# A change to a kernel

A Trainium2 kernel in Tile for eight cores. Each change is traced through the code before it is run; then its result is given, and at the end why.

## The inputs

From the reference program:

~~~python
kernel_name = 'mk_macaron_d1_jaxref_r8_1e8380'
~~~

The reference program's inputs, by name, type and shape, before any split over the cores:

~~~text
L0_attn_x: bfloat16 [32, 256, 128]
L0_attn_in_w1: bfloat16 [512, 128]
L0_attn_conv_w1: bfloat16 [256, 1, 4]
L0_attn_conv_b1: bfloat16 [256]
L0_attn_xp_w1: bfloat16 [40, 256]
L0_attn_dtp_w1: bfloat16 [256, 8]
L0_attn_dtp_b1: bfloat16 [256]
L0_attn_A_log1: bfloat16 [256, 16]
L0_attn_Dvec1: bfloat16 [256]
L0_attn_out_w1: bfloat16 [128, 256]
L0_attn_in_w2: bfloat16 [512, 128]
L0_attn_conv_w2: bfloat16 [256, 1, 4]
L0_attn_conv_b2: bfloat16 [256]
L0_attn_xp_w2: bfloat16 [40, 256]
L0_attn_dtp_w2: bfloat16 [256, 8]
L0_attn_dtp_b2: bfloat16 [256]
L0_attn_A_log2: bfloat16 [256, 16]
L0_attn_Dvec2: bfloat16 [256]
L0_attn_out_w2: bfloat16 [128, 256]
L0_ffn_gate_w: bfloat16 [8, 128]
L0_ffn_wg: bfloat16 [8, 512, 128]
L0_ffn_wu: bfloat16 [8, 512, 128]
L0_ffn_wd: bfloat16 [8, 128, 512]
~~~

## The kernel

This version passes the check below.

~~~python
import numpy as np
from concourse import mybir
import concourse.bass as bass
AF = mybir.ActivationFunctionType
ALU = mybir.AluOpType
AX = mybir.AxisListType
BF = mybir.dt.bfloat16
F32 = mybir.dt.float32
NB, L, H = 4, 256, 128
E, I = 8, 512
DI, NS, K = 256, 16, 4
P = 128
def input_shard_spec():
    return {"L0_attn_x": (("core_a", "core_b", "hbm"), None, None)}
def kernel(tc, ins, outs):
    nc = tc.nc
    V, S, G, T = nc.vector, nc.scalar, nc.gpsimd, nc.tensor
    x_in = ins["L0_attn_x"]
    out = outs[0]
    ident_d = nc.inline_tensor(np.eye(P, dtype=np.float32), name="ident_c")
    anti_d = nc.inline_tensor(np.ascontiguousarray(np.eye(P, dtype=np.float32)[::-1]), name="anti_c")
    from contextlib import ExitStack
    es = ExitStack()
    cp = es.enter_context(tc.sbuf_pool(name="const", bufs=1))
    wp = es.enter_context(tc.sbuf_pool(name="work", bufs=2))
    pp = es.enter_context(tc.psum_pool(name="ps", bufs=2))
    dp = es.enter_context(tc.tile_pool(name="dram", bufs=2, space=bass.MemoryType.DRAM))
    ph = {}
    def psum(shape, dt=F32):
        return pp.tile(shape, dt, name="mm", tag="mm")
    identf = cp.tile([P, P], F32, name="identf")
    antif = cp.tile([P, P], F32, name="antif")
    ident = cp.tile([P, P], BF, name="ident")
    anti = cp.tile([P, P], BF, name="anti")
    nc.sync.dma_start(out=identf[:], in_=ident_d[:, :])
    nc.scalar.dma_start(out=antif[:], in_=anti_d[:, :])
    V.tensor_copy(ident[:], identf[:])
    V.tensor_copy(anti[:], antif[:])
    ones1 = cp.tile([P, 1], F32, name="ones1")
    V.memset(ones1[:], 1.0)
    mhalf = cp.tile([P, 4], F32, name="mhalf")
    V.memset(mhalf[:], -0.5)
    sel_d = nc.inline_tensor(np.repeat(np.eye(8, dtype=np.float32)[:, :, None], P, axis=2), name="sel_c")
    sel = cp.tile([8, 8, P], BF, name="sel")
    x_sb = []
    for b in range(NB):
        xb = cp.tile([P, 2, H], BF, name=f"xb{b}")
        xf = cp.tile([P, 2, H], F32, name=f"xf{b}")
        nc.sync.dma_start(out=xb[:], in_=x_in[b].rearrange("(p k) h -> p k h", k=2))
        V.tensor_copy(xf[:], xb[:])
        x_sb.append(xf)
    gate_n = cp.tile([E, H], BF, name="gate_n")
    nc.sync.dma_start(out=gate_n[:], in_=ins["L0_ffn_gate_w"][:, :])
    gateT = cp.tile([H, E], BF, name="gateT")
    tp = psum([P, 1024], BF)
    T.transpose(tp[:, :E], gate_n[:], ident[:E, :E])
    V.tensor_copy(gateT[:], tp[:, :E])
    wgT = cp.tile([H, E, I], BF, name="wgT")
    wuT = cp.tile([H, E, I], BF, name="wuT")
    wdT = cp.tile([P, E, 4, H], BF, name="wdT")
    def load_expert(e):
        wgn = ph['w'].tile([P, 4, H], BF, name="wgn", bufs=3)
        wun = ph['w'].tile([P, 4, H], BF, name="wun", bufs=3)
        wdn = ph['w'].tile([H, I], BF, name="wdn", bufs=3)
        nc.sync.dma_start(out=wgn[:], in_=ins["L0_ffn_wg"][e].rearrange("(p c) h -> p c h", c=4))
        nc.scalar.dma_start(out=wun[:], in_=ins["L0_ffn_wu"][e].rearrange("(p c) h -> p c h", c=4))
        nc.sync.dma_start(out=wdn[:], in_=ins["L0_ffn_wd"][e])
        t1 = psum([P, 1024], BF)
        for c in range(4):
            T.transpose(t1[:, c * P:(c + 1) * P], wgn[:, c], ident[:])
        for c in range(4):
            T.transpose(t1[:, 512 + c * P:512 + (c + 1) * P], wun[:, c], ident[:])
        V.tensor_copy(wgT[:, e], t1[:, :512])
        S.copy(wuT[:, e], t1[:, 512:])
        t2 = psum([P, 1024], BF)
        wv = wdn[:].rearrange("h (p c) -> h c p", c=4)
        for c in range(4):
            T.transpose(t2[:, c * P:(c + 1) * P], wv[:, c], ident[:])
        V.tensor_copy(wdT[:, e], t2[:, :512].rearrange("p (c h) -> p c h", c=4))
    M = []
    def load_mamba(s):
        m = {}
        inw = ph['w'].tile([P, 4, H], BF, name="inw")
        nc.sync.dma_start(out=inw[:], in_=ins["L0_attn_in_w" + s].rearrange("(c p) h -> p c h", p=P))
        small = ph['w'].tile([P, 2, 31], BF, name="small")
        for (nm, lo, w) in (("conv_w", 0, 4), ("conv_b", 4, 1), ("dtp_w", 5, 8), ("dtp_b", 13, 1),
                            ("A_log", 14, 16), ("Dvec", 30, 1)):
            a = ins["L0_attn_" + nm + s]
            src = a.rearrange("(c p) -> p c", p=P).unsqueeze(2) if len(a.shape) == 1 else (
                a.rearrange("(c p) o k -> p c (o k)", p=P) if len(a.shape) == 3 else a.rearrange("(c p) k -> p c k", p=P))
            nc.scalar.dma_start(out=small[:, :, lo:lo + w], in_=src, allow_slow_non_contiguous=True)
        smf = cp.tile([P, 2, 31], F32, name="smf" + s)
        V.tensor_copy(smf[:], small[:])
        m["sm"] = smf
        A = cp.tile([P, 2, NS], F32, name="A" + s)
        S.activation(A[:], smf[:, :, 14:30], AF.Exp)
        V.tensor_scalar(A[:], A[:], -1.0, None, ALU.mult)
        m["A"] = A
        xpn = ph['w'].tile([40, DI], BF, name="xpn")
        nc.sync.dma_start(out=xpn[:], in_=ins["L0_attn_xp_w" + s][:, :])
        ouw = ph['w'].tile([P, DI], BF, name="ouw")
        nc.sync.dma_start(out=ouw[:], in_=ins["L0_attn_out_w" + s][:, :])
        cw = ph['w'].tile([P, 2, 4, H], BF, name="cw")
        for h in range(2):
            for k in range(4):
                V.tensor_scalar(cw[:, h, k], inw[:, h], smf[:, h, k:k + 1], None, ALU.mult)
        xiT = cp.tile([H, 2, 4, P], BF, name="xiT" + s)
        t1 = psum([P, 1024], BF)
        for h in range(2):
            for k in range(4):
                T.transpose(t1[:, (h * 4 + k) * P:(h * 4 + k + 1) * P], cw[:, h, k], ident[:])
        S.copy(xiT[:].rearrange("p a b c -> p (a b c)"), t1[:])
        zT = cp.tile([H, 2, P], BF, name="zT" + s)
        outT = cp.tile([P, 2, H], BF, name="outT" + s)
        xpT = cp.tile([P, 2, 40], BF, name="xpT" + s)
        dtT = ph['w'].tile([8, 2, P], BF, name="dtT")
        t2 = psum([P, 1024], BF)
        for h in range(2):
            T.transpose(t2[:, h * P:(h + 1) * P], inw[:, 2 + h], ident[:])
            T.transpose(t2[:, 256 + h * P:256 + (h + 1) * P], ouw[:, h * P:(h + 1) * P], ident[:])
            T.transpose(t2[:, 512 + h * 40:512 + (h + 1) * 40], xpn[:, h * P:(h + 1) * P], ident[:40, :40])
            T.transpose(t2[:8, 640 + h * P:640 + (h + 1) * P], small[:, h, 5:13], ident[:])
        V.tensor_copy(zT[:].rearrange("p a b -> p (a b)"), t2[:, :256])
        V.tensor_copy(outT[:].rearrange("p a b -> p (a b)"), t2[:, 256:512])
        V.tensor_copy(xpT[:].rearrange("p a b -> p (a b)"), t2[:, 512:592])
        V.tensor_copy(dtT[:].rearrange("p a b -> p (a b)"), t2[:8, 640:896])
        t3 = psum([P, 512])
        for h in range(2):
            T.matmul(t3[:, h * 256:(h + 1) * 256], xpn[:8, h * P:(h + 1) * P], dtT[:].rearrange("p a b -> p (a b)"),
                     start=True, stop=True)
        wdt = cp.tile([P, 2, DI], BF, name="wdt" + s)
        V.tensor_copy(wdt[:].rearrange("p a b -> p (a b)"), t3[:])
        dD = cp.tile([P, 2, P], BF, name="dD" + s)
        for h in range(2):
            V.tensor_scalar(dD[:, h], ident[:], smf[:, h, 30:31], None, ALU.mult)
        m.update(xiT=xiT, zT=zT, outT=outT, xpT=xpT, wdt=wdt, dD=dD)
        M.append(m)
    def layernorm(p):
        st = wp.tile([P, 4, 6], F32, name="st")
        mv = wp.tile([P, 4, 2], F32, name="mv")
        rs = wp.tile([P, 4], F32, name="rs")
        xn = wp.tile([P, 4, H], BF, name="xn", bufs=3)
        for k in range(4):
            V.bn_stats(st[:, k], x_sb[2 * p + k // 2][:, k % 2])
        for k in range(4):
            V.bn_aggr(mv[:, k], st[:, k])
        V.tensor_scalar(rs[:], mv[:, :, 1], 1e-5, None, ALU.add)
        G.tensor_tensor(rs[:], rs[:], mhalf[:], ALU.pow)
        for k in range(4):
            V.tensor_scalar(xn[:, k], x_sb[2 * p + k // 2][:, k % 2], mv[:, k, 0:1], rs[:, k:k + 1],
                            ALU.subtract, ALU.mult)
        return xn
    def route(p, fast):
        xnT = wp.tile([H, 4, P], BF, name="xnT")
        tx = psum([P, 1024], BF)
        xn = layernorm(p)
        for k in range(4):
            T.transpose(tx[:, k * P:(k + 1) * P], xn[:, k], ident[:])
        S.copy(xnT[:].rearrange("p a b -> p (a b)"), tx[:, :512])
        lg_ps = psum([P, 512])
        for k in range(4):
            T.matmul(lg_ps[:, k * 8:(k + 1) * 8], xnT[:, k], gateT[:], start=True, stop=True)
        sh = [P, 4, 8]
        lg = wp.tile(sh, F32, name="lg")
        V.tensor_copy(lg[:].rearrange("p a b -> p (a b)"), lg_ps[:, :32])
        srt = wp.tile(sh, F32, name="srt")
        for k in range(4):
            V.max(srt[:, k], lg[:, k])
        df = wp.tile([P, 4], F32, name="df")
        V.tensor_tensor(df[:], srt[:, :, 0], srt[:, :, 1], ALU.subtract)
        S.activation(df[:], df[:], AF.Tanh, scale=0.5)
        m1 = wp.tile(sh, F32, name="m1")
        V.tensor_tensor(m1[:], lg[:], srt[:, :, 0:1].broadcast_to(sh), ALU.is_ge)
        m2 = wp.tile(sh, F32, name="m2")
        V.tensor_tensor(m2[:], lg[:], srt[:, :, 1:2].broadcast_to(sh), ALU.is_ge)
        w2 = wp.tile([P, 4], F32, name="w2")
        V.tensor_scalar(w2[:], df[:], -0.25, 0.25, ALU.mult, ALU.add)
        V.tensor_scalar(df[:], df[:], 0.5, None, ALU.mult)
        V.tensor_tensor(m1[:], m1[:], df[:].unsqueeze(2).broadcast_to(sh), ALU.mult)
        V.tensor_tensor(m2[:], m2[:], w2[:].unsqueeze(2).broadcast_to(sh), ALU.mult)
        w = wp.tile(sh, BF, name="w")
        V.tensor_tensor(w[:], m1[:], m2[:], ALU.add)
        wt_ps = psum([P, 1024], BF)
        for k in range(4):
            T.transpose(wt_ps[:8, k * P:(k + 1) * P], w[:, k], ident[:])
        wt = wp.tile([8, 512], BF, name="wt")
        V.tensor_copy(wt[:], wt_ps[:8, :512])
        xw = ph['w'].tile([H, 8, 512], BF, name="xw", bufs=2)
        xv = xnT[:].rearrange("p a b -> p (a b)")
        if fast < E:
            wt_d = dp.tile([8, 512], BF, name="wt_d")
            nc.sync.dma_start(out=wt_d[:], in_=wt[:])
            wrep = ph['w'].tile([P, 8, 512], BF, name="wrep", bufs=1)
            nc.sync.dma_start(out=wrep[:, fast:], in_=wt_d[fast:].unsqueeze(0).broadcast_to([P, 8 - fast, 512]))
        for e in range(E):
            if e < fast:
                wr_ps = psum([P, 512])
                T.matmul(wr_ps[:], sel[:, e], wt[:], start=True, stop=True)
                V.tensor_tensor(xw[:, e], wr_ps[:], xv, ALU.mult)
            else:
                G.tensor_tensor(xw[:, e], wrep[:, e], xv, ALU.mult)
        return xv, xw
    def moe(p, mp, rt):
        xv, xw = rt
        acc = mp.tile([P, 4, H], F32, name="acc", bufs=2)
        for e in range(E):
            for ic in range(4):
                g = mp.tile([P, 512], F32, name="g", bufs=2)
                u = mp.tile([P, 512], F32, name="u", bufs=2)
                T.matmul(g[:], wgT[:, e, ic * P:(ic + 1) * P], xv, start=True, stop=True)
                T.matmul(u[:], wuT[:, e, ic * P:(ic + 1) * P], xw[:, e], start=True, stop=True)
                sg = ph['w'].tile([P, 512], BF, name="sg", bufs=3)
                S.activation(sg[:], g[:], AF.Silu)
                hd = ph['w'].tile([P, 512], BF, name="hd", bufs=3)
                V.tensor_tensor(hd[:], sg[:], u[:], ALU.mult)
                for k in range(4):
                    T.matmul(acc[:, k], hd[:, k * P:(k + 1) * P], wdT[:, e, ic],
                             start=(e == 0 and ic == 0 and k == 0), stop=(e == E - 1 and ic == 3),
                             skip_group_check=True)
                yield
        for i in range(2):
            xb = x_sb[2 * p + i]
            V.tensor_tensor(xb[:], xb[:], acc[:, 2 * i:2 * i + 2], ALU.add)
        yield
    D = []
    for r in range(2):
        D.append(dict(
            xc=cp.tile([P, 2, 2, 512], BF, name=f"xc{r}"), sz=cp.tile([P, 2, 2, 512], BF, name=f"sz{r}"),
            dl=cp.tile([P, 2, 2, 512], F32, name=f"dl{r}"), ds=cp.tile([P, 2, 512], F32, name=f"ds{r}"),
            du=cp.tile([P, 2, 2, 512], BF, name=f"du{r}"), cbu=cp.tile([P, 2, 512], BF, name=f"cbu{r}"),
            bc=dp.tile([32, 2, 512], BF, name=f"bc{r}", bufs=1)))
    ones16 = cp.tile([16, P], BF, name="ones16")
    V.memset(ones16[:], 1.0)
    xns = {}
    def pre(p, r):
        c0 = p * 256
        if r == 0:
            xns[p] = layernorm(p)
            yield
        if True:
            m, d = M[r], D[r]
            sm = m["sm"]
            tx = psum([P, 2, 2, P])
            for i in range(2):
                for k in range(2):
                    T.matmul(tx[:, k, i], xns[p][:, 2 * i + (k if r == 0 else 1 - k)], ident[:] if r == 0 else anti[:],
                             start=True, stop=True)
            xT = wp.tile([H, 2, 2, 2 + P], BF, name="xT")
            G.memset(xT[:, :, :, 0:2], 0.0)
            S.copy(xT[:, :, :, 2:], tx[:])
            yield
            for h in range(2):
                xc_ps = psum([P, 2, 2, P])
                for q in range(2):
                    for tap in range(4):
                        o = q - 3 + tap
                        T.matmul(xc_ps[:, q], m["xiT"][:, h, tap], xT[:, o % 2, :, 2 + o // 2:2 + o // 2 + P],
                                 start=(tap == 0), stop=(tap == 3))
                S.activation(d["xc"][:, h, :, c0:c0 + 256], xc_ps[:].rearrange("p a b c -> p a (b c)"), AF.Silu,
                             bias=sm[:, h, 4:5])
                z_ps = psum([P, 2, 2, P])
                for q in range(2):
                    T.matmul(z_ps[:, q], m["zT"][:, h], xT[:, q, :, 2:], start=True, stop=True)
                S.activation(d["sz"][:, h, :, c0:c0 + 256], z_ps[:].rearrange("p a b c -> p a (b c)"), AF.Silu)
                yield
            xs = [d["xc"][:, kk, :, c0:c0 + 256] for kk in range(2)]
            bc_ps = psum([P, 2, 256])
            for kk in range(2):
                T.matmul(bc_ps[:32], m["xpT"][:, kk, 8:40], xs[kk], start=(kk == 0), stop=(kk == 1))
            bc = wp.tile([32, 2, 256], BF, name="bc")
            S.copy(bc[:], bc_ps[:32])
            nc.sync.dma_start(out=d["bc"][:, :, c0:c0 + 256], in_=bc[:])
            c_ps = psum([P, 512])
            for kk in range(2):
                T.matmul(c_ps[:16, :256], m["xpT"][:, kk, 24:40], d["xc"][:, kk, 0, c0:c0 + 256],
                         start=(kk == 0), stop=(kk == 1))
            cb = wp.tile([16, 256], BF, name="cb")
            V.tensor_tensor(cb[:], bc[:16, 0], c_ps[:16, :256], ALU.mult)
            yield
            cb_ps = psum([P, 512])
            T.matmul(cb_ps[:, :256], ones16[:], cb[:], start=True, stop=True)
            cbr = wp.tile([P, 256], BF, name="cbr", bufs=4)
            S.copy(cbr[:], cb_ps[:, :256])
            d[f"cbr{p}"] = cbr
            yield
    def gates(p, r):
        c0 = p * 256
        m, d = M[r], D[r]
        sm = m["sm"]
        for h in range(2):
            dl_ps = psum([P, 2, 256])
            for kk in range(2):
                T.matmul(dl_ps[:], m["wdt"][:, kk, h * P:(h + 1) * P], d["xc"][:, kk, :, c0:c0 + 256],
                         start=(kk == 0), stop=(kk == 1))
            lo = wp.tile([P, 2, 256], F32, name="lo")
            V.tensor_scalar(lo[:], dl_ps[:], sm[:, h, 13:14], 30.0, ALU.add, ALU.min)
            S.activation(lo[:], lo[:], AF.Exp)
            S.activation(lo[:], lo[:], AF.Ln, bias=ones1[:])
            dl = d["dl"][:, h, :, c0:c0 + 256]
            V.scalar_tensor_tensor(dl, dl_ps[:], sm[:, h, 13:14], lo[:], ALU.add, ALU.max)
            V.tensor_tensor(d["du"][:, h, :, c0:c0 + 256], dl, d["xc"][:, h, :, c0:c0 + 256], ALU.mult)
            G.tensor_tensor(d["ds"][:, h, c0:c0 + 256], d["dl"][:, h, 0, c0:c0 + 256], d["dl"][:, h, 1, c0:c0 + 256],
                            ALU.add)
            G.tensor_tensor(d["cbu"][:, h, c0:c0 + 256], d["du"][:, h, 0, c0:c0 + 256], d[f"cbr{p}"][:], ALU.mult)
            yield
    def core(r, sp):
        m, d = M[r], D[r]
        A = m["A"]
        ygs = []
        for h in range(2):
            y_ps = sp.tile([P, 2, 512], F32, name="y", bufs=1)
            T.matmul(y_ps[:, 0], m["dD"][:, h], d["xc"][:, h, 0], start=True, stop=False)
            T.matmul(y_ps[:, 1], m["dD"][:, h], d["xc"][:, h, 1], start=True, stop=False)
            for q in range(8):
                n0 = 2 * q
                br = ph['w'].tile([P, 2, 2, 512], BF, name="br", bufs=2)
                cr = ph['w'].tile([P, 2, 2, 512], BF, name="cr", bufs=3)
                nc.sync.dma_start(out=br[:], in_=d["bc"][n0:n0 + 2].unsqueeze(0).broadcast_to([P, 2, 2, 512]))
                nc.sync.dma_start(out=cr[:, :, 1], in_=d["bc"][16 + n0:18 + n0, 1].unsqueeze(0).broadcast_to([P, 2, 512]))
                nc.sync.dma_start(out=cr[:, :, 0, 0:511],
                                  in_=d["bc"][16 + n0:18 + n0, 0, 1:512].unsqueeze(0).broadcast_to([P, 2, 511]))
                pd = ph['w'].tile([P, 2, 512], F32, name="pd", bufs=3)
                ao = ph['w'].tile([P, 2, 512], BF, name="ao", bufs=3)
                ae = ph['w'].tile([P, 2, 512], BF, name="ae", bufs=3)
                for n in range(2):
                    sc = A[:, h, n0 + n:n0 + n + 1]
                    S.activation(ao[:, n], d["dl"][:, h, 1], AF.Exp, scale=sc)
                    S.activation(pd[:, n], d["ds"][:, h], AF.Exp, scale=sc)
                    S.activation(ae[:, n, 0:511], d["dl"][:, h, 0, 1:512], AF.Exp, scale=sc)
                G.memset(pd[:].rearrange("p n (b j) -> p n b j", b=NB)[:, :, :, 0:1], 0.0)
                G.memset(ae[:].rearrange("p n (b j) -> p n b j", b=NB)[:, :, :, 127:128], 0.0)
                z = ph['w'].tile([P, 2, 2, 512], BF, name="z", bufs=3)
                V.tensor_tensor(z[:], br[:], d["du"][:, h].unsqueeze(1).broadcast_to([P, 2, 2, 512]), ALU.mult)
                v = ph['w'].tile([P, 2, 512], BF, name="v", bufs=3)
                V.tensor_tensor(v[:], ao[:], z[:, :, 0], ALU.mult)
                db = sp.tile([P, 2, 512], F32, name="db", bufs=2)
                for n in range(2):
                    T.matmul(db[:, n], ident[:], z[:, n, 1], start=True, stop=False)
                    T.matmul(db[:, n], ident[:], v[:, n], start=False, stop=True)
                hs = ph['w'].tile([P, 2, 512], BF, name="hs", bufs=3)
                V.tensor_tensor_scan(hs[:].rearrange("p a b -> p (a b)"), pd[:].rearrange("p a b -> p (a b)"),
                                     db[:].rearrange("p a b -> p (a b)"), 0.0, ALU.mult, ALU.add)
                to = ph['w'].tile([P, 2, 512], BF, name="to", bufs=3)
                t1 = ph['w'].tile([P, 2, 512], BF, name="t1", bufs=3)
                te = ph['w'].tile([P, 2, 512], BF, name="te", bufs=3)
                G.tensor_tensor(to[:], hs[:], cr[:, :, 1], ALU.mult)
                V.tensor_tensor(t1[:], hs[:], ae[:], ALU.mult)
                G.tensor_tensor(te[:, :, 0:511], t1[:, :, 0:511], cr[:, :, 0, 0:511], ALU.mult)
                for n in range(2):
                    last = q == 7 and n == 1
                    T.matmul(y_ps[:, 1], ident[:], to[:, n], start=False, stop=last)
                    T.matmul(y_ps[:, 0, 1:512], ident[:], te[:, n, 0:511], start=False, stop=False, skip_group_check=True)
                yield
            T.matmul(y_ps[:, 0], ident[:], d["cbu"][:, h], start=False, stop=True)
            yg = ph['w'].tile([P, 2, 512], BF, name="yg", bufs=2)
            V.tensor_tensor(yg[:], y_ps[:], d["sz"][:, h], ALU.mult)
            ygs.append(yg)
        for p in range(2):
            o_ps = psum([P, 4, H])
            for i in range(2):
                for k in range(2):
                    for h in range(2):
                        c = (2 * p + i) * P
                        T.matmul(o_ps[:, 2 * i + k], ygs[h][:, k, c:c + P], m["outT"][:, h], start=(h == 0), stop=(h == 1))
            for i in range(2):
                xb = x_sb[2 * p + i]
                V.tensor_tensor(xb[:], xb[:], o_ps[:, 2 * i:2 * i + 2], ALU.add)
    def finish(b):
        mine = cp.tile([P, 2 * H], BF, name=f"mine{b}")
        V.tensor_copy(mine[:], x_sb[b][:].rearrange("p a b -> p (a b)"))
        every = ph['w'].tile([P, 8, 2 * H], BF, name="every", bufs=1)
        with tc.collective(replica_groups=[list(range(8))], shared_outs=[every[:]], sems=1) as cc:
            (recv,) = cc.sems
            cc.remote_dma_broadcast_einops(every[:], mine[:], remote_sem=recv, repeat="R p f -> S p R f")
            cc.wait_inc(recv, 16, acquire=[every[:]])
        ov = out.rearrange("(r b) (p k) h -> b p r (k h)", b=NB, k=2)
        nc.sync.dma_start(out=ov[b], in_=every[:])
    def drain(*gens):
        live = list(gens)
        while live:
            for g in list(live):
                try:
                    next(g)
                except StopIteration:
                    live.remove(g)
    from itertools import chain
    with tc.psum_pool(name="moe1", bufs=2) as mp, tc.sbuf_pool(name="moe1s", bufs=2) as ph["w"]:
        sel_f = ph["w"].tile([8, 8, P], F32, name="sel_f", bufs=1)
        nc.scalar.dma_start(out=sel_f[:], in_=sel_d[:, :, :])
        G.tensor_copy(sel[:], sel_f[:])
        load_expert(0)
        rt = [route(0, 3)]
        m0 = moe(0, mp, rt[0])
        for e in range(1, E):
            load_expert(e)
            for _ in range(4):
                next(m0)
        rt.append(route(1, 0))
        drain(m0)
        load_mamba("1")
        load_mamba("2")
        drain(moe(1, mp, rt[1]), pre(0, 0))
    drain(pre(1, 0))
    with tc.psum_pool(name="ssm", bufs=1, reuse_waits="tile") as sp, tc.sbuf_pool(name="ssms", bufs=2, reuse_waits="tile") as ph["w"]:
        drain(gates(0, 0), gates(1, 0))
        c0 = core(0, sp)
        next(c0)
        next(c0)
        drain(chain(pre(0, 1), pre(1, 1), gates(0, 1), gates(1, 1)), c0)
        drain(core(1, sp))
    with tc.psum_pool(name="moe2", bufs=2, reuse_waits="tile") as mp, tc.sbuf_pool(name="moe2s", bufs=2, reuse_waits="tile") as ph["w"]:
        for p in range(2):
            drain(moe(p, mp, route(p, 3 - 3 * p)))
            for i in range(2):
                finish(2 * p + i)
    es.close()
~~~

## The check

Each version is built for the chip and then run in the instruction-level simulator with its race detector on. The run must end, and the outputs must be finite and agree with the reference within bounds. A version can fail by a data race, a semaphore race, a deadlock, NaN or inf, wrong values, a read of memory that it has not written, or a refusal by the build. The simulator fills memory that was never written with NaN and refuses most reads of bytes that still belong to an earlier tile. Tile gives a tile its slot at its first write; tiles of one tag take their slots in the order in which the code first writes them, while other ready work may be reordered; a deadlock over slots is found when the kernel is built. The race detector takes semaphore waits and drains, with what follows from them, as order. Queue order serves between TensorE's matmuls and transposes, except in the row-tile case below; on another engine it does not order a compute instruction's write after an earlier compute instruction's read, whatever the distance. It also counts as data races, when nothing orders them, two engines on one PSUM bank and 32-partition quadrant, reads included; two matmuls from different row tiles of one tiling mode into one bank and quadrant; and two Pool instructions in which different Q7 cores both read or both write the same 16 partitions, the cores being counted from each operand's start partition. A wait on an engine's compute instruction covers its earlier compute instructions. Most reads of SBUF or PSUM bytes last written under another tensor's name are refused, padding included.

## Change 1, to the kernel above

~~~diff
--- before.py
+++ after.py
@@ -23,8 +23,11 @@
     es = ExitStack()
     cp = es.enter_context(tc.sbuf_pool(name="const", bufs=1))
     wp = es.enter_context(tc.sbuf_pool(name="work", bufs=2))
+    rp = es.enter_context(tc.sbuf_pool(name="route", bufs=2))
     pp = es.enter_context(tc.psum_pool(name="ps", bufs=2))
     dp = es.enter_context(tc.tile_pool(name="dram", bufs=2, space=bass.MemoryType.DRAM))
+    from itertools import chain
+    from contextlib import nullcontext
     ph = {}
     def psum(shape, dt=F32):
         return pp.tile(shape, dt, name="mm", tag="mm")
@@ -135,71 +138,98 @@
             V.tensor_scalar(dD[:, h], ident[:], smf[:, h, 30:31], None, ALU.mult)
         m.update(xiT=xiT, zT=zT, outT=outT, xpT=xpT, wdt=wdt, dD=dD)
         M.append(m)
-    def layernorm(p):
+    def layernorm(p, box):
         st = wp.tile([P, 4, 6], F32, name="st")
         mv = wp.tile([P, 4, 2], F32, name="mv")
         rs = wp.tile([P, 4], F32, name="rs")
         xn = wp.tile([P, 4, H], BF, name="xn", bufs=3)
+        box.append(xn)
         for k in range(4):
             V.bn_stats(st[:, k], x_sb[2 * p + k // 2][:, k % 2])
         for k in range(4):
             V.bn_aggr(mv[:, k], st[:, k])
         V.tensor_scalar(rs[:], mv[:, :, 1], 1e-5, None, ALU.add)
         G.tensor_tensor(rs[:], rs[:], mhalf[:], ALU.pow)
+        yield
         for k in range(4):
             V.tensor_scalar(xn[:, k], x_sb[2 * p + k // 2][:, k % 2], mv[:, k, 0:1], rs[:, k:k + 1],
                             ALU.subtract, ALU.mult)
-        return xn
-    def route(p, fast):
-        xnT = wp.tile([H, 4, P], BF, name="xnT")
+    def route(p, fast, res):
+        xnT = rp.tile([H, 4, P], BF, name="xnT")
+        xn_box = []
+        yield from layernorm(p, xn_box)
+        xn = xn_box[0]
+        yield
         tx = psum([P, 1024], BF)
-        xn = layernorm(p)
         for k in range(4):
             T.transpose(tx[:, k * P:(k + 1) * P], xn[:, k], ident[:])
+        yield
         S.copy(xnT[:].rearrange("p a b -> p (a b)"), tx[:, :512])
+        yield
         lg_ps = psum([P, 512])
         for k in range(4):
             T.matmul(lg_ps[:, k * 8:(k + 1) * 8], xnT[:, k], gateT[:], start=True, stop=True)
+        yield
         sh = [P, 4, 8]
         lg = wp.tile(sh, F32, name="lg")
         V.tensor_copy(lg[:].rearrange("p a b -> p (a b)"), lg_ps[:, :32])
         srt = wp.tile(sh, F32, name="srt")
         for k in range(4):
             V.max(srt[:, k], lg[:, k])
-        df = wp.tile([P, 4], F32, name="df")
-        V.tensor_tensor(df[:], srt[:, :, 0], srt[:, :, 1], ALU.subtract)
-        S.activation(df[:], df[:], AF.Tanh, scale=0.5)
         m1 = wp.tile(sh, F32, name="m1")
-        V.tensor_tensor(m1[:], lg[:], srt[:, :, 0:1].broadcast_to(sh), ALU.is_ge)
         m2 = wp.tile(sh, F32, name="m2")
-        V.tensor_tensor(m2[:], lg[:], srt[:, :, 1:2].broadcast_to(sh), ALU.is_ge)
-        w2 = wp.tile([P, 4], F32, name="w2")
-        V.tensor_scalar(w2[:], df[:], -0.25, 0.25, ALU.mult, ALU.add)
-        V.tensor_scalar(df[:], df[:], 0.5, None, ALU.mult)
-        V.tensor_tensor(m1[:], m1[:], df[:].unsqueeze(2).broadcast_to(sh), ALU.mult)
-        V.tensor_tensor(m2[:], m2[:], w2[:].unsqueeze(2).broadcast_to(sh), ALU.mult)
         w = wp.tile(sh, BF, name="w")
-        V.tensor_tensor(w[:], m1[:], m2[:], ALU.add)
+        if fast:
+            df = wp.tile([P, 4], F32, name="df")
+            V.tensor_tensor(df[:], srt[:, :, 0], srt[:, :, 1], ALU.subtract)
+            S.activation(df[:], df[:], AF.Tanh, scale=0.5)
+            V.tensor_tensor(m1[:], lg[:], srt[:, :, 0:1].broadcast_to(sh), ALU.is_ge)
+            V.tensor_tensor(m2[:], lg[:], srt[:, :, 1:2].broadcast_to(sh), ALU.is_ge)
+            yield
+            w2 = wp.tile([P, 4], F32, name="w2")
+            V.tensor_scalar(w2[:], df[:], -0.25, 0.25, ALU.mult, ALU.add)
+            V.tensor_scalar(df[:], df[:], 0.5, None, ALU.mult)
+            V.tensor_tensor(m1[:], m1[:], df[:].unsqueeze(2).broadcast_to(sh), ALU.mult)
+            V.tensor_tensor(m2[:], m2[:], w2[:].unsqueeze(2).broadcast_to(sh), ALU.mult)
+            V.tensor_tensor(w[:], m1[:], m2[:], ALU.add)
+        else:
+            V.tensor_tensor(m1[:], lg[:], srt[:, :, 0:1].broadcast_to(sh), ALU.subtract)
+            S.activation(m1[:], m1[:], AF.Exp)
+            V.tensor_tensor(m2[:], lg[:], srt[:, :, 1:2].broadcast_to(sh), ALU.is_ge)
+            yield
+            V.tensor_tensor(m1[:], m1[:], m2[:], ALU.mult)
+            sm_ = wp.tile([P, 4], F32, name="sm_")
+            V.tensor_reduce(sm_[:], m1[:], AX.X, ALU.add)
+            V.tensor_scalar(sm_[:], sm_[:], 2.0, None, ALU.mult)
+            V.reciprocal(sm_[:], sm_[:])
+            V.tensor_tensor(w[:], m1[:], sm_[:].unsqueeze(2).broadcast_to(sh), ALU.mult)
+        yield
         wt_ps = psum([P, 1024], BF)
         for k in range(4):
             T.transpose(wt_ps[:8, k * P:(k + 1) * P], w[:, k], ident[:])
+        yield
         wt = wp.tile([8, 512], BF, name="wt")
         V.tensor_copy(wt[:], wt_ps[:8, :512])
-        xw = ph['w'].tile([H, 8, 512], BF, name="xw", bufs=2)
+        xw = rp.tile([H, 8, 512], BF, name="xw")
         xv = xnT[:].rearrange("p a b -> p (a b)")
+        res.append((xv, xw))
         if fast < E:
             wt_d = dp.tile([8, 512], BF, name="wt_d")
             nc.sync.dma_start(out=wt_d[:], in_=wt[:])
-            wrep = ph['w'].tile([P, 8, 512], BF, name="wrep", bufs=1)
+            wrep = rp.tile([P, 8, 512], BF, name="wrep", bufs=1)
             nc.sync.dma_start(out=wrep[:, fast:], in_=wt_d[fast:].unsqueeze(0).broadcast_to([P, 8 - fast, 512]))
+        yield
+        yield
         for e in range(E):
             if e < fast:
                 wr_ps = psum([P, 512])
                 T.matmul(wr_ps[:], sel[:, e], wt[:], start=True, stop=True)
                 V.tensor_tensor(xw[:, e], wr_ps[:], xv, ALU.mult)
-            else:
+            elif fast:
                 G.tensor_tensor(xw[:, e], wrep[:, e], xv, ALU.mult)
-        return xv, xw
+            elif e % 4 == 0:
+                V.tensor_tensor(xw[:, e:e + 4], wrep[:, e:e + 4], xv.unsqueeze(1).broadcast_to([P, 4, 512]), ALU.mult)
+                yield
     def moe(p, mp, rt):
         xv, xw = rt
         acc = mp.tile([P, 4, H], F32, name="acc", bufs=2)
@@ -210,7 +240,7 @@
                 T.matmul(g[:], wgT[:, e, ic * P:(ic + 1) * P], xv, start=True, stop=True)
                 T.matmul(u[:], wuT[:, e, ic * P:(ic + 1) * P], xw[:, e], start=True, stop=True)
                 sg = ph['w'].tile([P, 512], BF, name="sg", bufs=3)
-                S.activation(sg[:], g[:], AF.Silu)
+                ph['silu'] = S.activation(sg[:], g[:], AF.Silu)
                 hd = ph['w'].tile([P, 512], BF, name="hd", bufs=3)
                 V.tensor_tensor(hd[:], sg[:], u[:], ALU.mult)
                 for k in range(4):
@@ -222,149 +252,261 @@
             xb = x_sb[2 * p + i]
             V.tensor_tensor(xb[:], xb[:], acc[:, 2 * i:2 * i + 2], ALU.add)
         yield
-    D = []
-    for r in range(2):
-        D.append(dict(
-            xc=cp.tile([P, 2, 2, 512], BF, name=f"xc{r}"), sz=cp.tile([P, 2, 2, 512], BF, name=f"sz{r}"),
-            dl=cp.tile([P, 2, 2, 512], F32, name=f"dl{r}"), ds=cp.tile([P, 2, 512], F32, name=f"ds{r}"),
-            du=cp.tile([P, 2, 2, 512], BF, name=f"du{r}"), cbu=cp.tile([P, 2, 512], BF, name=f"cbu{r}"),
-            bc=dp.tile([32, 2, 512], BF, name=f"bc{r}", bufs=1)))
+    D = {}
+    for p in range(2):
+        for r in range(2):
+            D[p, r] = dict(
+                xc=cp.tile([P, 2, 2, 256], BF, name=f"xc{p}{r}"), sz=cp.tile([P, 2, 2, 256], BF, name=f"sz{p}{r}"),
+                cbr=cp.tile([P, 256], BF, name=f"cbr{p}{r}"),
+                bc=dp.tile([32, 2, 256], BF, name=f"bc{p}{r}", bufs=1))
     ones16 = cp.tile([16, P], BF, name="ones16")
     V.memset(ones16[:], 1.0)
     xns = {}
+    def pre_tx(p, r):
+        tx = psum([P, 2, 2, P])
+        for i in range(2):
+            for k in range(2):
+                T.matmul(tx[:, k, i], xns[p][0][:, 2 * i + (k if r == 0 else 1 - k)], ident[:] if r == 0 else anti[:],
+                         start=True, stop=True)
+        return tx
+    def pre_xt(p, r, tx):
+        xT = wp.tile([H, 2, 2, 2 + P], BF, name="xT")
+        G.memset(xT[:, :, :, 0:2], 0.0)
+        S.copy(xT[:, :, :, 2:], tx[:])
+        D[p, r]["xT"] = xT
+    def pre_xc(p, r, h, ps):
+        m, xT = M[r], D[p, r]["xT"]
+        xc_ps = ps([P, 2, 2, P])
+        for q in range(2):
+            for tap in range(4):
+                o = q - 3 + tap
+                T.matmul(xc_ps[:, 1 - q], m["xiT"][:, h, tap], xT[:, o % 2, :, 2 + o // 2:2 + o // 2 + P],
+                         start=(tap == 0), stop=(tap == 3))
+        return lambda: S.activation(D[p, r]["xc"][:, h], xc_ps[:].rearrange("p a b c -> p a (b c)"), AF.Silu,
+                                    bias=m["sm"][:, h, 4:5])
+    def pre_z(p, r, h, ps):
+        m, xT = M[r], D[p, r]["xT"]
+        z_ps = ps([P, 2, 2, P])
+        for q in range(2):
+            T.matmul(z_ps[:, 1 - q], m["zT"][:, h], xT[:, q, :, 2:], start=True, stop=True)
+        return lambda: S.activation(D[p, r]["sz"][:, h], z_ps[:].rearrange("p a b c -> p a (b c)"), AF.Silu)
+    def pre_bc(p, r):
+        m, d = M[r], D[p, r]
+        bc_ps = psum([P, 2, 256])
+        for kk in range(2):
+            T.matmul(bc_ps[:32], m["xpT"][:, kk, 8:40], d["xc"][:, kk], start=(kk == 0), stop=(kk == 1))
+        c_ps = psum([P, 512])
+        for kk in range(2):
+            T.matmul(c_ps[:16, :256], m["xpT"][:, kk, 24:40], d["xc"][:, kk, 1], start=(kk == 0), stop=(kk == 1))
+        yield
+        bc = wp.tile([32, 2, 256], BF, name="bc")
+        S.copy(bc[:], bc_ps[:32])
+        nc.sync.dma_start(out=d["bc"][:], in_=bc[:])
+        cb = wp.tile([16, 256], BF, name="cb")
+        V.tensor_tensor(cb[:], bc[:16, 1], c_ps[:16, :256], ALU.mult)
+        yield
+        cb_ps = psum([P, 512])
+        T.matmul(cb_ps[:, :256], ones16[:], cb[:], start=True, stop=True)
+        yield
+        S.copy(d["cbr"][:], cb_ps[:, :256])
     def pre(p, r):
-        c0 = p * 256
         if r == 0:
-            xns[p] = layernorm(p)
+            xns[p] = []
+            yield from layernorm(p, xns[p])
+        pre_xt(p, r, pre_tx(p, r))
+        yield
+        for h in range(2):
+            pre_xc(p, r, h, psum)()
+            pre_z(p, r, h, psum)()
             yield
-        if True:
-            m, d = M[r], D[r]
-            sm = m["sm"]
-            tx = psum([P, 2, 2, P])
-            for i in range(2):
-                for k in range(2):
-                    T.matmul(tx[:, k, i], xns[p][:, 2 * i + (k if r == 0 else 1 - k)], ident[:] if r == 0 else anti[:],
-                             start=True, stop=True)
-            xT = wp.tile([H, 2, 2, 2 + P], BF, name="xT")
-            G.memset(xT[:, :, :, 0:2], 0.0)
-            S.copy(xT[:, :, :, 2:], tx[:])
-            yield
-            for h in range(2):
-                xc_ps = psum([P, 2, 2, P])
-                for q in range(2):
-                    for tap in range(4):
-                        o = q - 3 + tap
-                        T.matmul(xc_ps[:, q], m["xiT"][:, h, tap], xT[:, o % 2, :, 2 + o // 2:2 + o // 2 + P],
-                                 start=(tap == 0), stop=(tap == 3))
-                S.activation(d["xc"][:, h, :, c0:c0 + 256], xc_ps[:].rearrange("p a b c -> p a (b c)"), AF.Silu,
-                             bias=sm[:, h, 4:5])
-                z_ps = psum([P, 2, 2, P])
-                for q in range(2):
-                    T.matmul(z_ps[:, q], m["zT"][:, h], xT[:, q, :, 2:], start=True, stop=True)
-                S.activation(d["sz"][:, h, :, c0:c0 + 256], z_ps[:].rearrange("p a b c -> p a (b c)"), AF.Silu)
-                yield
-            xs = [d["xc"][:, kk, :, c0:c0 + 256] for kk in range(2)]
-            bc_ps = psum([P, 2, 256])
-            for kk in range(2):
-                T.matmul(bc_ps[:32], m["xpT"][:, kk, 8:40], xs[kk], start=(kk == 0), stop=(kk == 1))
-            bc = wp.tile([32, 2, 256], BF, name="bc")
-            S.copy(bc[:], bc_ps[:32])
-            nc.sync.dma_start(out=d["bc"][:, :, c0:c0 + 256], in_=bc[:])
-            c_ps = psum([P, 512])
-            for kk in range(2):
-                T.matmul(c_ps[:16, :256], m["xpT"][:, kk, 24:40], d["xc"][:, kk, 0, c0:c0 + 256],
-                         start=(kk == 0), stop=(kk == 1))
-            cb = wp.tile([16, 256], BF, name="cb")
-            V.tensor_tensor(cb[:], bc[:16, 0], c_ps[:16, :256], ALU.mult)
-            yield
-            cb_ps = psum([P, 512])
-            T.matmul(cb_ps[:, :256], ones16[:], cb[:], start=True, stop=True)
-            cbr = wp.tile([P, 256], BF, name="cbr", bufs=4)
-            S.copy(cbr[:], cb_ps[:, :256])
-            d[f"cbr{p}"] = cbr
-            yield
+        yield from pre_bc(p, r)
     def gates(p, r):
-        c0 = p * 256
-        m, d = M[r], D[r]
+        m, d = M[r], D[p, r]
         sm = m["sm"]
+        d["dl"] = dlt = wp.tile([P, 1028], F32, name="dl")
+        d["ds"] = ds = wp.tile([P, 2, 256], F32, name="ds")
+        d["du"] = du = wp.tile([P, 2, 2, 256], BF, name="du")
+        d["cbu"] = cbu = wp.tile([P, 2, 256], BF, name="cbu")
+        G.memset(dlt[:, 1024:1028], 0.0)
+        dps = []
         for h in range(2):
             dl_ps = psum([P, 2, 256])
             for kk in range(2):
-                T.matmul(dl_ps[:], m["wdt"][:, kk, h * P:(h + 1) * P], d["xc"][:, kk, :, c0:c0 + 256],
-                         start=(kk == 0), stop=(kk == 1))
+                T.matmul(dl_ps[:], m["wdt"][:, kk, h * P:(h + 1) * P], d["xc"][:, kk], start=(kk == 0), stop=(kk == 1))
+            dps.append(dl_ps)
+        yield
+        los = []
+        for h in range(2):
             lo = wp.tile([P, 2, 256], F32, name="lo")
-            V.tensor_scalar(lo[:], dl_ps[:], sm[:, h, 13:14], 30.0, ALU.add, ALU.min)
-            S.activation(lo[:], lo[:], AF.Exp)
-            S.activation(lo[:], lo[:], AF.Ln, bias=ones1[:])
-            dl = d["dl"][:, h, :, c0:c0 + 256]
-            V.scalar_tensor_tensor(dl, dl_ps[:], sm[:, h, 13:14], lo[:], ALU.add, ALU.max)
-            V.tensor_tensor(d["du"][:, h, :, c0:c0 + 256], dl, d["xc"][:, h, :, c0:c0 + 256], ALU.mult)
-            G.tensor_tensor(d["ds"][:, h, c0:c0 + 256], d["dl"][:, h, 0, c0:c0 + 256], d["dl"][:, h, 1, c0:c0 + 256],
-                            ALU.add)
-            G.tensor_tensor(d["cbu"][:, h, c0:c0 + 256], d["du"][:, h, 0, c0:c0 + 256], d[f"cbr{p}"][:], ALU.mult)
-            yield
-    def core(r, sp):
-        m, d = M[r], D[r]
-        A = m["A"]
-        ygs = []
-        for h in range(2):
-            y_ps = sp.tile([P, 2, 512], F32, name="y", bufs=1)
-            T.matmul(y_ps[:, 0], m["dD"][:, h], d["xc"][:, h, 0], start=True, stop=False)
-            T.matmul(y_ps[:, 1], m["dD"][:, h], d["xc"][:, h, 1], start=True, stop=False)
-            for q in range(8):
-                n0 = 2 * q
-                br = ph['w'].tile([P, 2, 2, 512], BF, name="br", bufs=2)
-                cr = ph['w'].tile([P, 2, 2, 512], BF, name="cr", bufs=3)
-                nc.sync.dma_start(out=br[:], in_=d["bc"][n0:n0 + 2].unsqueeze(0).broadcast_to([P, 2, 2, 512]))
-                nc.sync.dma_start(out=cr[:, :, 1], in_=d["bc"][16 + n0:18 + n0, 1].unsqueeze(0).broadcast_to([P, 2, 512]))
-                nc.sync.dma_start(out=cr[:, :, 0, 0:511],
-                                  in_=d["bc"][16 + n0:18 + n0, 0, 1:512].unsqueeze(0).broadcast_to([P, 2, 511]))
-                pd = ph['w'].tile([P, 2, 512], F32, name="pd", bufs=3)
-                ao = ph['w'].tile([P, 2, 512], BF, name="ao", bufs=3)
-                ae = ph['w'].tile([P, 2, 512], BF, name="ae", bufs=3)
-                for n in range(2):
-                    sc = A[:, h, n0 + n:n0 + n + 1]
-                    S.activation(ao[:, n], d["dl"][:, h, 1], AF.Exp, scale=sc)
-                    S.activation(pd[:, n], d["ds"][:, h], AF.Exp, scale=sc)
-                    S.activation(ae[:, n, 0:511], d["dl"][:, h, 0, 1:512], AF.Exp, scale=sc)
-                G.memset(pd[:].rearrange("p n (b j) -> p n b j", b=NB)[:, :, :, 0:1], 0.0)
-                G.memset(ae[:].rearrange("p n (b j) -> p n b j", b=NB)[:, :, :, 127:128], 0.0)
-                z = ph['w'].tile([P, 2, 2, 512], BF, name="z", bufs=3)
-                V.tensor_tensor(z[:], br[:], d["du"][:, h].unsqueeze(1).broadcast_to([P, 2, 2, 512]), ALU.mult)
-                v = ph['w'].tile([P, 2, 512], BF, name="v", bufs=3)
-                V.tensor_tensor(v[:], ao[:], z[:, :, 0], ALU.mult)
-                db = sp.tile([P, 2, 512], F32, name="db", bufs=2)
-                for n in range(2):
-                    T.matmul(db[:, n], ident[:], z[:, n, 1], start=True, stop=False)
-                    T.matmul(db[:, n], ident[:], v[:, n], start=False, stop=True)
-                hs = ph['w'].tile([P, 2, 512], BF, name="hs", bufs=3)
-                V.tensor_tensor_scan(hs[:].rearrange("p a b -> p (a b)"), pd[:].rearrange("p a b -> p (a b)"),
-                                     db[:].rearrange("p a b -> p (a b)"), 0.0, ALU.mult, ALU.add)
-                to = ph['w'].tile([P, 2, 512], BF, name="to", bufs=3)
-                t1 = ph['w'].tile([P, 2, 512], BF, name="t1", bufs=3)
-                te = ph['w'].tile([P, 2, 512], BF, name="te", bufs=3)
-                G.tensor_tensor(to[:], hs[:], cr[:, :, 1], ALU.mult)
-                V.tensor_tensor(t1[:], hs[:], ae[:], ALU.mult)
-                G.tensor_tensor(te[:, :, 0:511], t1[:, :, 0:511], cr[:, :, 0, 0:511], ALU.mult)
-                for n in range(2):
-                    last = q == 7 and n == 1
-                    T.matmul(y_ps[:, 1], ident[:], to[:, n], start=False, stop=last)
-                    T.matmul(y_ps[:, 0, 1:512], ident[:], te[:, n, 0:511], start=False, stop=False, skip_group_check=True)
-                yield
-            T.matmul(y_ps[:, 0], ident[:], d["cbu"][:, h], start=False, stop=True)
-            yg = ph['w'].tile([P, 2, 512], BF, name="yg", bufs=2)
-            V.tensor_tensor(yg[:], y_ps[:], d["sz"][:, h], ALU.mult)
-            ygs.append(yg)
-        for p in range(2):
-            o_ps = psum([P, 4, H])
-            for i in range(2):
-                for k in range(2):
-                    for h in range(2):
-                        c = (2 * p + i) * P
-                        T.matmul(o_ps[:, 2 * i + k], ygs[h][:, k, c:c + P], m["outT"][:, h], start=(h == 0), stop=(h == 1))
-            for i in range(2):
-                xb = x_sb[2 * p + i]
-                V.tensor_tensor(xb[:], xb[:], o_ps[:, 2 * i:2 * i + 2], ALU.add)
+            V.tensor_scalar(lo[:], dps[h][:], sm[:, h, 13:14], 30.0, ALU.add, ALU.min)
+            los.append(lo)
+        with tc.issue_after(ph["silu"].ins) if (p, r) == (0, 0) else nullcontext():
+            for h in range(2):
+                S.activation(los[h][:], los[h][:], AF.Exp)
+            for h in range(2):
+                S.activation(los[h][:], los[h][:], AF.Ln, bias=ones1[:])
+        yield
+        for h in range(2):
+            dl = dlt[:, h * 512:(h + 1) * 512].rearrange("p (s j) -> p s j", s=2)
+            V.scalar_tensor_tensor(dl, dps[h][:], sm[:, h, 13:14], los[h][:], ALU.add, ALU.max)
+            V.tensor_tensor(du[:, h], dl, d["xc"][:, h], ALU.mult)
+            G.tensor_tensor(ds[:, h], dl[:, 0], dl[:, 1], ALU.add)
+            G.tensor_tensor(cbu[:, h], du[:, h, 1], d["cbr"][:], ALU.mult)
+    def fetch_b(p, r, h, q):
+        n0 = 4 * q
+        d = D[p, r]
+        br = ph['w'].tile([P, 4, 2, 256], BF, name="br", bufs=2)
+        nc.sync.dma_start(out=br[:], in_=d["bc"][n0:n0 + 4].unsqueeze(0).broadcast_to([P, 4, 2, 256]))
+        return dict(p=p, r=r, h=h, q=q, d=d, br=br)
+    def fetch_c(t):
+        n0, d = 4 * t["q"], t["d"]
+        t["cr"] = cr = ph['w'].tile([P, 4, 2, 256], BF, name="cr", bufs=3)
+        nc.sync.dma_start(out=cr[:, :, 0], in_=d["bc"][16 + n0:20 + n0, 0].unsqueeze(0).broadcast_to([P, 4, 256]))
+        nc.sync.dma_start(out=cr[:, :, 1, 0:255],
+                          in_=d["bc"][16 + n0:20 + n0, 1, 1:256].unsqueeze(0).broadcast_to([P, 4, 255]))
+    def exps(t):
+        h, n0, d = t["h"], 4 * t["q"], t["d"]
+        A = M[t["r"]]["A"]
+        t["aa"] = aa = ph['w'].tile([P, 4, 2, 256], BF, name="aa", bufs=4)
+        t["pd"] = pd = ph['w'].tile([P, 4, 256], F32, name="pd", bufs=3)
+        dl = d["dl"][:, h * 512:h * 512 + 514].rearrange("p (s j) -> p s j", s=2)[:, :, 0:256]
+        for n in range(4):
+            S.activation(aa[:, n], dl, AF.Exp, scale=A[:, h, n0 + n:n0 + n + 1])
+        for n in range(4):
+            S.activation(pd[:, n], d["ds"][:, h], AF.Exp, scale=A[:, h, n0 + n:n0 + n + 1])
+    def cut(t):
+        G.memset(t["pd"][:].rearrange("p n (b j) -> p n b j", b=2)[:, :, :, 0:1], 0.0)
+        G.memset(t["aa"][:].rearrange("p n s (b j) -> p n s b j", b=2)[:, :, 1, :, 127:128], 0.0)
+    def weigh_z(t):
+        t["z"] = z = ph['w'].tile([P, 4, 2, 256], BF, name="z", bufs=2)
+        du = t["d"]["du"][:, t["h"]].rearrange("p s j -> p (s j)")
+        V.tensor_tensor(z[:].rearrange("p n s j -> p n (s j)"), t["br"][:].rearrange("p n s j -> p n (s j)"),
+                        du.unsqueeze(1).broadcast_to([P, 4, 512]), ALU.mult)
+    def weigh_v(t):
+        t["v"] = v = ph['w'].tile([P, 4, 256], BF, name="v", bufs=2)
+        V.tensor_tensor(v[:], t["aa"][:, :, 0], t["z"][:, :, 1], ALU.mult)
+    def pairsum(t, sp):
+        t["db"] = db = sp.tile([P, 4, 256], F32, name="db", bufs=2)
+        for n in range(0, 4, 2):
+            T.matmul(db[:, n:n + 2], ident[:], t["z"][:, n:n + 2, 0], start=True, stop=False)
+        for n in range(0, 4, 2):
+            T.matmul(db[:, n:n + 2], ident[:], t["v"][:, n:n + 2], start=False, stop=True)
+    def scan(t):
+        t["hs"] = hs = ph['w'].tile([P, 4, 256], BF, name="hs", bufs=2)
+        V.tensor_tensor_scan(hs[:].rearrange("p a b -> p (a b)"), t["pd"][:].rearrange("p a b -> p (a b)"),
+                             t["db"][:].rearrange("p a b -> p (a b)"), 0.0, ALU.mult, ALU.add)
+        t["to"] = to = ph['w'].tile([P, 4, 256], BF, name="to", bufs=2)
+        G.tensor_tensor(to[:], hs[:], t["cr"][:, :, 0], ALU.mult)
+    def carry(t):
+        t["t1"] = t1 = ph['w'].tile([P, 4, 256], BF, name="t1", bufs=2)
+        t["te"] = te = ph['w'].tile([P, 4, 256], BF, name="te", bufs=2)
+        V.tensor_tensor(t1[:], t["hs"][:], t["aa"][:, :, 1], ALU.mult)
+        G.tensor_tensor(te[:, :, 0:255], t1[:, :, 0:255], t["cr"][:, :, 1, 0:255], ALU.mult)
+    cur = {}
+    def emit_y(t, sp):
+        r, h, q, d = t["r"], t["h"], t["q"], t["d"]
+        if q == 0:
+            cur["y"] = sp.tile([P, 2, 256], F32, name="y", bufs=1)
+            T.matmul(cur["y"][:], M[r]["dD"][:, h], d["xc"][:, h], start=True, stop=False, skip_group_check=True)
+        y_ps = cur["y"]
+        for n in range(4):
+            T.matmul(y_ps[:, 0], ident[:], t["to"][:, n], start=False, stop=q == 3 and n == 3, skip_group_check=True)
+        for n in range(4):
+            T.matmul(y_ps[:, 1, 1:256], ident[:], t["te"][:, n, 0:255], start=False, stop=False, skip_group_check=True)
+        if q == 3:
+            T.matmul(y_ps[:, 1], ident[:], d["cbu"][:, h], start=False, stop=True, skip_group_check=True)
+    def gate_y(t):
+        yg = ph['w'].tile([P, 2, 256], BF, name="yg", bufs=4)
+        V.tensor_tensor(yg[:], cur["y"][:], t["d"]["sz"][:, t["h"]], ALU.mult)
+        t["d"]["yg", t["h"]] = yg
+    def out_proj(p, r):
+        o_ps = psum([P, 4, H])
+        for i in range(2):
+            for k in range(2):
+                for h in range(2):
+                    T.matmul(o_ps[:, 2 * i + k], D[p, r]["yg", h][:, 1 - k, i * P:(i + 1) * P], M[r]["outT"][:, h],
+                             start=(h == 0), stop=(h == 1))
+        yield
+        for i in range(2):
+            xb = x_sb[2 * p + i]
+            V.tensor_tensor(xb[:], xb[:], o_ps[:, 2 * i:2 * i + 2], ALU.add)
+    def pre_late(p, sp):
+        def ps3(shape, dt=F32):
+            return sp.tile(shape, dt, name="sd", bufs=1)
+        txs = [pre_tx(p, r) for r in range(2)]
+        yield
+        for r in range(2):
+            pre_xt(p, r, txs[r])
+        yield
+        a = [pre_xc(p, 0, 0, psum), pre_xc(p, 0, 1, psum), pre_xc(p, 1, 0, ps3)]
+        yield
+        a[0]()
+        f = pre_xc(p, 1, 1, psum)
+        a[1]()
+        g = pre_z(p, 0, 0, psum)
+        a[2]()
+        a = pre_z(p, 0, 1, ps3)
+        f()
+        f = pre_z(p, 1, 0, psum)
+        g()
+        g = pre_z(p, 1, 1, psum)
+        a()
+        f()
+        g()
+        yield
+        yield from pre_bc(p, 0)
+        yield from pre_bc(p, 1)
+    def core(sp, rt):
+        U = [(p, r, h, q) for p in range(2) for r in range(2) for h in range(2) for q in range(4)]
+        N = len(U)
+        u = {}
+        side = chain(gates(0, 1), pre_late(1, sp), gates(1, 0), gates(1, 1))
+        tail = []
+        for i in range(3):
+            u[i] = fetch_b(*U[i])
+            if i < 2:
+                fetch_c(u[i])
+            exps(u[i])
+            if i < 2:
+                weigh_z(u[i])
+                weigh_v(u[i])
+                pairsum(u[i], sp)
+        cut(u[0])
+        for i in range(N + 1):
+            if i + 3 < N:
+                u[i + 3] = fetch_b(*U[i + 3])
+                exps(u[i + 3])
+            if i + 2 < N:
+                fetch_c(u[i + 2])
+            if i < N:
+                scan(u[i])
+                if i + 1 < N:
+                    cut(u[i + 1])
+            if i + 2 < N:
+                weigh_z(u[i + 2])
+            if i < N:
+                carry(u[i])
+            if i + 2 < N:
+                weigh_v(u[i + 2])
+            if i >= 1:
+                t = u[i - 1]
+                emit_y(t, sp)
+                if i + 2 < N:
+                    pairsum(u[i + 2], sp)
+                if t["q"] == 3:
+                    gate_y(t)
+                    if t["h"] == 1:
+                        tail.append(out_proj(t["p"], t["r"]))
+                        if (t["p"], t["r"]) == (0, 1):
+                            tail.append(route(0, 0, rt))
+            elif i + 2 < N:
+                pairsum(u[i + 2], sp)
+            next(side, None)
+            while tail and next(tail[0], 0) == 0:
+                tail.pop(0)
+        for g in tail:
+            for _ in g:
+                pass
     def finish(b):
         mine = cp.tile([P, 2 * H], BF, name=f"mine{b}")
         V.tensor_copy(mine[:], x_sb[b][:].rearrange("p a b -> p (a b)"))
@@ -383,34 +525,42 @@
                     next(g)
                 except StopIteration:
                     live.remove(g)
-    from itertools import chain
+    def run(g):
+        for _ in g:
+            pass
+    EN = mybir.EngineType
     with tc.psum_pool(name="moe1", bufs=2) as mp, tc.sbuf_pool(name="moe1s", bufs=2) as ph["w"]:
         sel_f = ph["w"].tile([8, 8, P], F32, name="sel_f", bufs=1)
         nc.scalar.dma_start(out=sel_f[:], in_=sel_d[:, :, :])
         G.tensor_copy(sel[:], sel_f[:])
         load_expert(0)
-        rt = [route(0, 3)]
+        rt = []
+        run(route(0, 3, rt))
         m0 = moe(0, mp, rt[0])
         for e in range(1, E):
             load_expert(e)
             for _ in range(4):
                 next(m0)
-        rt.append(route(1, 0))
+            if e == 3:
+                run(route(1, 1, rt))
         drain(m0)
         load_mamba("1")
         load_mamba("2")
-        drain(moe(1, mp, rt[1]), pre(0, 0))
-    drain(pre(1, 0))
+        drain(moe(1, mp, rt[1]), chain(pre(0, 0), pre(0, 1)))
+    xns[1] = []
+    run(layernorm(1, xns[1]))
+    rt = []
     with tc.psum_pool(name="ssm", bufs=1, reuse_waits="tile") as sp, tc.sbuf_pool(name="ssms", bufs=2, reuse_waits="tile") as ph["w"]:
-        drain(gates(0, 0), gates(1, 0))
-        c0 = core(0, sp)
-        next(c0)
-        next(c0)
-        drain(chain(pre(0, 1), pre(1, 1), gates(0, 1), gates(1, 1)), c0)
-        drain(core(1, sp))
+        run(gates(0, 0))
+        with tc.manual_schedule(engines={EN.PE, EN.Activation, EN.DVE, EN.Pool}):
+            core(sp, rt)
     with tc.psum_pool(name="moe2", bufs=2, reuse_waits="tile") as mp, tc.sbuf_pool(name="moe2s", bufs=2, reuse_waits="tile") as ph["w"]:
-        for p in range(2):
-            drain(moe(p, mp, route(p, 3 - 3 * p)))
-            for i in range(2):
-                finish(2 * p + i)
+        r1 = route(1, 3, rt)
+        m0 = moe(0, mp, rt[0])
+        drain(m0, r1)
+        finish(0)
+        finish(1)
+        drain(moe(1, mp, rt[1]))
+        finish(2)
+        finish(3)
     es.close()
~~~

### Trace

1. Hunks in order.
- Pools: a new SBUF pool `rp` ("route", bufs=2); the import of `chain` moves up and that of `nullcontext` is new.
- `layernorm` becomes a generator returning `xn` through `box`.
- `route` becomes a generator: `xnT`, `xw`, `wrep` move to `rp`; a softmax branch for `fast == 0`; yields.
- `moe` stores `ph['silu']`.
- `D` is keyed by `(p, r)`, with 256-column tiles; slot 0 now holds q=1 (odd) and slot 1 holds q=0 (even).
- `pre` is split up; `gates` is in three parts and makes `dl`, `ds`, `du`, `cbu` in `wp` (bufs=2).
- `core` becomes a software pipeline over 32 units with `side` and `tail`; PSUM tags are `db`, `y`, `sd`.
- Driver: `manual_schedule` over PE, Activation, DVE, Pool around `core`; the final phase is reordered.

2. PSUM in the ssm phase. `mm` has two one-bank slots, `db` is `[P, 4, 256]` F32 = 4 KiB = two banks times two bufs = 4, `y` is 2 KiB = 1, `sd` = 1. The sum is 2+4+1+1 = 8 banks, which is exactly what the Trainium skill gives per partition on its PSUM page. It fits.

3. Do the parity swaps agree? `xc_ps[:, 1 - q]` puts odd steps in slot 0. `v = aa[:,:,0] * z[:,:,1]` is the odd decay times the even input; `pairsum` adds `z[:, n:n+2, 0]`, the odd input. `cr[:, :, 0]` is odd C, and `cr[:, :, 1, 0:255]` is even C shifted by one. `cb` uses `bc[:16, 1]` and `xc[:, kk, 1]`, both even. `out_proj` takes `[:, 1 - k]`. The swap is consistent.

4. Does the `aa` view of `dl` run into wrong bytes? `[h*512 : h*512+514]` split into s=2 has step 257, so slot 1 is columns 257 to 512 for h=0 and 769 to 1024 for h=1. Column 512 is h=1's first value and column 1024 is covered by `G.memset(dlt[:, 1024:1028], 0.0)`. The resulting index 255 is then zeroed by `cut` at `127:128` of each block. The view is sound once `gates` has written the tile.

5. Accumulation in `y`: the first matmul covers all of `[P, 2, 256]`, a whole bank, with `start=True`. Every later matmul has `start=False`, so no second clear occurs in that bank. `te` column 255 and `cr` column 255 of slot 1 stay unwritten, and the reads stop at 255. This is clean.

6. When is each side step emitted relative to its consumer? `next(side, None)` runs once, near the end of each trip `i`. `gates` has two yields. `pre_late` has four of its own (after `txs`, after `pre_xt`, after the three `pre_xc`, after the big block) plus three from each `pre_bc`, so ten.
- i=0: `gates(0,1)` to its first yield; i=1: to its second.
- i=2: its last part, then `txs`.
- i=3, 4, 5: the rest of `pre_late` up to its fourth yield.
- i=6, 7, 8: `pre_bc(1,0)`; i=9: its `cbr` copy and the start of `pre_bc(1,1)`; i=10, 11: its other yields.
- i=12: the `cbr` copy, then `gates(1,0)` to its first yield.
- i=13: `gates(1,0)` to its second yield.
- i=14: the last part of `gates(1,0)`.

7. First consumer, first boundary: unit 8 is `(0,1,0,0)`; `exps(u[i + 3])` reaches it at i=5, while `dl`, `ds`, `du` of `(0,1)` are written at i=2. That is in order.

8. Second boundary: `U` has 16 units for p=0, so unit 16 is `(1,0,0,0)`. `u[i + 3] = fetch_b(*U[i + 3])` and `exps(u[i + 3])` reach it at i=13, at the top of the trip. `fetch_b` reads `d["bc"]` of `(1,0)`, written by the DMA traced at i=7, which is fine. `exps` then reads `d["dl"][:, 0:514]` and `d["ds"][:, 0]`. The Python keys exist, since part one ran at i=12, so there is no KeyError. By then only `G.memset(dlt[:, 1024:1028], 0.0)` has touched the new `dl`. The writers `V.scalar_tensor_tensor(dl, ...)` and `G.tensor_tensor(ds[:, h], ...)` are in part three, i=14.

9. Could something reorder the write before the read? Tile tracks dependences in the order in which instructions are traced, so a read traced first gets a write-after-read edge, never a read-after-write one. `manual_schedule` names Activation, DVE and Pool; its internals are not printed, but nothing shown can turn the later write into the source of the earlier read. The `tail` loop does not advance `side` either.

10. What is read? `dl` is the third tile of its tag with two bufs, so its slot was that of `gates(0,0)`; columns 0 to 511 still carry that tile's bytes. `ds` of `(1,0)` has no write at all yet, hence no first write to give it a slot. The following trip repeats the fault: `weigh_z(u[16])` at i=14 reads `du` of `(1,0)` before the `next(side)` of that same trip writes it.

11. Other boundary: `gates(1,1)` runs at i=14, 15, 16, and unit 24 reaches `exps` at i=21, so that one is in time. Slot reuse: `dl` of `(0,0)` is last read at i=4 and `cbu` at i=8, before i=12. `cbu` of `(0,1)` is read by `emit_y` at i=16, ahead of that trip's side write. No cycle arises here.

12. Does `mm` with two slots deadlock at i=9? `c_ps` waits for `o_ps`, released by the DVE adds of `out_proj` later in i=9. Those adds need only PE work already issued, and DVE has nothing before them that needs `c_ps`. It drains.

13. Routing without `fast`: exp(lg − max) masked by the top two and divided by twice the sum is the former weight with its factor 0.5. `broadcast_to([P, 4, 512])` matches `xw[:, e:e + 4]`. The values agree.

14. Weighing: the certain fault is at trip 13, where `exps` for unit 16 reads `dl` and `ds` one trip before `gates(1,0)` writes them. The expected failure is a refused read of unwritten or earlier-tile bytes. A builder error or slot deadlock over the unwritten `ds` is the alternative form; wrong values would come only if the stale bytes were let through.

Verdict before the run: it reads memory that it has not written, or goes out of bounds (chance of passing: 5 in 100).

### Result

The version read memory that it had not written, or went out of bounds.

~~~text
concourse.bass_interp.WorkerFailure: Worker process crashed during simulation: 1 (exit code 1), 2 (exit code 1), 3 (exit code 1), 4 (exit code 1), 5 (exit code 1), 6 (exit code 1), 7 (exit code 1), 8 (exit code 1)
Worker 1 raised RuntimeError: Attempt to read data for sbuf tensor dl_2333 (id: 430) accessed memory that's potentially conflicting with
- dl_1551 (line 326, id: 264)
(The other workers' errors are in this exception's `raised`, and on stderr.)
~~~

## Trying a fix

Steps 8 and 10 found this fault: `dl_2333` (id 430) is likely the `dl` of `gates(1, 0)`, and `dl_1551` (line 326, id 264) that of `gates(0, 0)`, its slot's earlier owner. Running `gates(1, 0)` before `pre_bc(1, 1)` supplies the writes by trip 11.

~~~diff
--- before.py
+++ after.py
@@ -456,10 +456,9 @@
         yield
         yield from pre_bc(p, 0)
-        yield from pre_bc(p, 1)
     def core(sp, rt):
         U = [(p, r, h, q) for p in range(2) for r in range(2) for h in range(2) for q in range(4)]
         N = len(U)
         u = {}
-        side = chain(gates(0, 1), pre_late(1, sp), gates(1, 0), gates(1, 1))
+        side = chain(gates(0, 1), pre_late(1, sp), gates(1, 0), pre_bc(1, 1), gates(1, 1))
         tail = []
         for i in range(3):
~~~

`gates(1, 0)` now runs in trips 9 to 11, ahead of the reads in trips 13 and 14, and after the last use of its slots in trip 8. `pre_bc(1, 1)` fills trips 11 to 14, and `gates(1, 1)` still ends in trip 16, after `emit_y` reads the old `cbu`. In trip 9 the second `dl_ps` waits for `o_ps`, as `c_ps` did. A hidden second fault is the main risk. Chance of passing: 82 in 100.

The patched version passed the check.

The run confirms that the new order passes the check; it was not run on a chip. The patch cures the fault: the writes of `dl`, `ds` and `du` now precede their reads, with no wait added by hand. `pre_bc(1, 1)` gives up two trips of lead, ending at i=14 instead of i=12, still before unit 24's fetch at i=21. Extra `next(side, None)` calls are another place, but they must not bring `gates(1, 1)` so far forward that its `cbu` write stands in Pool's queue ahead of Pool work that `emit_y` needs before its last read of the old `cbu`.

## Why change 1 failed

The check refuses most reads of bytes that still belong to an earlier tile, a rule given in its text, and the message shows this read refused. A pad memset gives the new `dl` its slot but does not fill columns 0 to 513.

Before the change, `drain(gates(0, 0), gates(1, 0))` ended before `core(0, sp)` began, and the drain holding `gates(0, 1)` and `gates(1, 1)` ended before `core(1, sp)`. `dl`, `ds` and `du` were `cp` tiles that took no other tile's slot.

A chip would be harmed (not run): the code computes the decays of group `(1, 0)`'s first two units, 16 and 17, from stale data, since `exps` traces them at the top of trips 13 and 14, before the writes at the end of trip 14.

The trace in hindsight. The deciding steps are 8 and 10, and the recount of trips agrees.

Step 5's "no second clear occurs in that bank" holds only within one `y` tile. `emit_y` issues `start=True` at each `q == 0`, so eight `y` tiles clear the one-slot bank in turn; this is harmless, as `gate_y` reads each tile first.

Step 9 rests partly on the unprinted internals of `manual_schedule`. The result settles step 14's doubt: the builder did not stop it, and the simulator refused the `dl` read. The further early read in step 10, `du` at i=14, is absent from the patched version, which writes it at i=11; no run tested it alone. Step 10 leaves out that `exps` for unit 17 also reads `dl` and `ds` too early, at the top of trip 14.

To carry over. When a software pipeline advances a side generator one yield per trip, count its yields up to the last writing part and compare that trip with the earliest prefetching reader at each group boundary. A partial first write, such as a pad memset, does not fill the tile.
